# A change to a kernel

A Trainium2 kernel in raw Bass. Each change is traced through the code before it is run; then its result is given, and at the end why.

## The inputs

From the reference program:

~~~python
kernel_name = 'mk_sandwich_d2_jaxref_r4_8460d9'
~~~

The reference program's inputs, by name, type and shape:

~~~text
L0_attn_tokens: float32 [2, 1024, 512]
L0_attn_Wqg: float32 [512, 3072]
L0_attn_Wkv: float32 [512, 3072]
L0_attn_Wo: float32 [2048, 512]
L0_attn_ls_iaw: float32 [16]
L0_attn_ls_hws: float32 [16]
L0_ffn_gate_up_packed: int32 [2816, 64]
L0_ffn_gate_up_scales: float16 [4, 2816]
L0_ffn_down_packed: int32 [512, 176]
L0_ffn_down_scales: float16 [11, 512]
L1_attn_Wq: float32 [512, 512]
L1_attn_Wk: float32 [128, 512]
L1_attn_Wv: float32 [128, 512]
L1_attn_Wo: float32 [512, 512]
L1_ffn_gate_w: float32 [1408, 512]
L1_ffn_up_w: float32 [1408, 512]
L1_ffn_down_w: float32 [512, 1408]
L1_ffn_gate_s: float32 [1408]
L1_ffn_up_s: float32 [1408]
L1_ffn_down_s: float32 [512]
~~~

## The kernel

This version passes the check below. Parts that the changes do not touch are left out, as marked.

~~~python
import math
from collections import namedtuple
from contextlib import ExitStack
import concourse.bass as bass
from concourse import mybir
F32 = mybir.dt.float32
F32R = mybir.dt.float32r
BF16 = mybir.dt.bfloat16
F16 = mybir.dt.float16
I32 = mybir.dt.int32
ALU = mybir.AluOpType
ACT = mybir.ActivationFunctionType
AX = mybir.AxisListType
P = 128
B, N, D = 2, 1024, 512
# ... lines 16 to 20 left out
KI = INTER // P
G1, GS1, HD1 = 8, 4, 16
C1 = D + 2 * G1 * HD1
LN_EPS, RMS_EPS, NORM_EPS = 1e-5, 1e-6, 1e-12
RSQRT_MAGIC = float(0x5F3759DF)
OTHER = 27 * N
PAIRS = ((0, 0), (0, 1), (1, 0))
def place(t):
    return (t + NT // 2) % NT
class Stage:
    def __init__(self, nc, name):
        self.nc, self.name, self.ctx, self.sems = nc, name, ExitStack(), []
    def __enter__(self):
        return self
    def __exit__(self, *e):
        if e[0] is None:
            numbers = sorted(s.num for s in self.sems)
            for i, n in enumerate(numbers):
                if i == 0 or numbers[i - 1] != n - 1:
                    first = n
                if i + 1 == len(numbers) or numbers[i + 1] != n + 1:
                    self.nc.sync.sem_clear(range(first, n + 1))
            self.nc.all_engine_barrier()
        return self.ctx.__exit__(*e)
    def part(self, name):
        p = Stage(self.nc, name)
        p.ctx, p.sems = self.ctx, self.sems
        return p
    def sb(self, name, shape, dt=F32):
        return self.ctx.enter_context(self.nc.sbuf_tensor(f"{self.name}_{name}", shape, dt))
    def ps(self, name, shape=(P, 512), dt=F32):
        return self.ctx.enter_context(self.nc.psum_tensor(f"{self.name}_{name}", list(shape), dt))
    def sem(self, name):
        s = self.ctx.enter_context(self.nc.semaphore(f"{self.name}_{name}"))
        self.sems.append(s)
        return s
class Region:
    def __init__(self, nc, base, tag, lo=0):
        self.nc, self.base, self.tag, self.at = nc, base, tag, lo
    def sb(self, name, shape, dt=F32):
        t = self.nc.alloc_sbuf_tensor_at(f"{self.tag}_{name}", shape, dt, offset=self.base + 4 * self.at)
        self.at += math.prod(shape[1:]) * {F32: 4, F32R: 4, I32: 4, F16: 2}[dt] // 4
        return t
class Extra:
    def sync(self, sp, t):
        pass
    def tensor(self, pe, t):
        pass
    def scalar(self, act, t):
        pass
    def vector(self, dve, t):
        pass
class Chain:
    def __init__(self, eng, sem):
        self.eng, self.sem, self.count, self.base = eng, sem, 0, 0
    def __call__(self, ins):
        self.mark(ins)
        self.settle()
    def mark(self, ins):
        ins.then_inc(self.sem, 1)
        self.count += 1
    def settle(self):
# ... lines 83 to 88 stand in the diff
        link(dve.scalar_tensor_tensor(out=tmp, in0=y, scalar=-0.5, in1=x, op0=ALU.mult, op1=ALU.mult))
        link(dve.tensor_tensor(tmp, tmp, y, ALU.mult))
        link(dve.scalar_tensor_tensor(out=y, in0=tmp, scalar=1.5, in1=y, op0=ALU.add, op1=ALU.mult))
RSQRT_LINKS = 10
_S2 = -(0.5 ** (1 / 3))
_S1 = (-_S2 / 2) ** (1 / 3)
_S0 = -((_S1 / 2) ** (1 / 3))
COLUMN_SCALES = (_S0, _S1, _S2)
COLUMN_MAGIC = RSQRT_MAGIC + math.log2(-_S0) * 2 ** 23 - 2.0 ** 31
def rsqrt_column(link, dve, y, x, tmp):
    link(dve.tensor_scalar(y.bitcast(I32), x.bitcast(I32), -0.5, COLUMN_MAGIC, ALU.mult, ALU.add))
    for scale in COLUMN_SCALES:
        link(dve.scalar_tensor_tensor(out=tmp, in0=x, scalar=y, in1=y, op0=ALU.mult, op1=ALU.mult))
        link(dve.scalar_tensor_tensor(out=y, in0=tmp, scalar=-3 * scale * scale, in1=y, op0=ALU.add, op1=ALU.mult))
COLUMN_LINKS = 7
def copy_scaled(dve, out, in_):
    return dve.tensor_scalar(out, in_, 1.0, None, ALU.mult)
Constants = namedtuple("Constants", "sync gpsimd scalar vector s_ident")
def constants(st, K):
    s_fill, s_ident, s_scal, s_e, s_fillm = (st.sem(n) for n in ("fill", "ident", "scal", "e", "fillm"))
    raw = st.sb("raw", [P, 2, H0])
    def sync(sp):
        for j, name in enumerate(("ls_iaw", "ls_hws")):
            sp.dma_start(raw[:, j, :], K[name].rearrange("(o h) -> o h", o=1).to_broadcast([P, H0])).then_inc(s_scal, 16)
    def gpsimd(pool):
        pool.memset(K["ident"][:], 0.0).then_inc(s_fill, 1)
        pool.wait_ge(s_fill, 1)
        pool.affine_select(out=K["ident"][:], in_=K["ident"][:], compare_op=ALU.not_equal, fill=1.0,
                           base=0, pattern=[[-1, P]], channel_multiplier=1).then_inc(s_ident, 1)
        for name, sign in (("mask_q", 1), ("mask_k", -1)):
            m = K[name]
            pool.memset(m[:], 0.0).then_inc(s_fillm, 1)
            pool.wait_ge(s_fillm, 1 if sign == 1 else 3)
            pool.affine_select(out=m[:], in_=m[:], compare_op=ALU.is_ge, fill=-1.0e30, base=0,
                               pattern=[[-sign, P]], channel_multiplier=sign).then_inc(s_fillm, 1)
    def scalar(act):
        act.wait_ge(s_scal, 32)
        act.activation(K["scal"][:, 0:2, :], raw[:], ACT.Exp).then_inc(s_e, 1)
    def vector(dve):
        dve.wait_ge(s_ident, 1)
        dve.tensor_copy(K["ident_r"][:], K["ident"][:])
        dve.tensor_copy(K["ident_b"][:], K["ident"][:])
        dve.wait_ge(s_fillm, 4)
        dve.tensor_copy(K["mask_x"][0:P // 2, :], K["mask_k"][P // 2:P, :])
        dve.tensor_copy(K["mask_x"][P // 2:P, :], K["mask_k"][0:P // 2, :])
        dve.wait_ge(s_e, 1)
        link = Chain(dve, s_fill)
        link.body(1)
        link(dve.tensor_scalar(K["scal"][:, 2, :], K["scal"][:, 0, :], 1.0, None, ALU.add))
        link(dve.reciprocal(K["scal"][:, 0, :], K["scal"][:, 2, :]))
        link(dve.tensor_scalar(K["scal"][:, 2, :], K["scal"][:, 0, :], -1.0, 1.0, ALU.mult, ALU.add))
    return Constants(sync, gpsimd, scalar, vector, s_ident)
class EnterTokens:
    def __init__(self, st, mem, tr_ps, K, x_in, prefetch=(), slots=6):
        self.SLOTS = slots
        self.K, self.x_in, self.prefetch, self.tr_ps = K, x_in, prefetch, tr_ps
        self.x = [mem.sb(f"x{i}", [P, D]) for i in range(self.SLOTS)]
        self.stats, self.mv = st.sb("stats", [P, NT, 6]), st.sb("mv", [P, NT, 2])
        self.rstd, self.var, self.tmp, self.shift = (st.sb(f"sm{i}", [P, NT]) for i in range(4))
        self.spare = st.sb("spare", [P, 1])
        self.s_load = [st.sem(f"load{t}") for t in range(NT)]
        self.s_stat, self.s_hat, self.s_tr, self.s_dve = st.sem("stat"), st.sem("hat"), st.sem("tr"), st.sem("dve")
# ... lines 151 to 189 left out
    def transposes(self, pe, t):
        pe.wait_ge(self.s_hat, t + 1)
        if t >= len(self.tr_ps):
            pe.wait_ge(self.s_xt_lo, t - len(self.tr_ps) + 1)
        for k in range(KD):
            tr = pe.transpose(self.tr_ps[t % len(self.tr_ps)][:, k * P:(k + 1) * P], self.x[t % self.SLOTS][:, k * P:(k + 1) * P], self.K["ident"][:])
        tr.then_inc(self.s_tr, 1)
    def xt_hi(self, act, t):
        act.wait_ge(self.s_tr, t + 1)
        act.activation(self.K["xT"][0][:, :, t * P:(t + 1) * P], self.tr_ps[t % len(self.tr_ps)][:].rearrange("p (k n) -> p k n", k=KD),
                       ACT.Copy).then_inc(self.s_xt_hi, 1)
    def xt_lo(self, dve, t):
        xT, dst = self.K["xT"], slice(t * P, (t + 1) * P)
        dve.wait_ge(self.s_xt_hi, t + 1)
        dve.tensor_tensor(xT[1][:, :, dst], self.tr_ps[t % len(self.tr_ps)][:].rearrange("p (k n) -> p k n", k=KD),
# ... lines 205 to 207 left out
def finish_tokens(st, mem, K, x_in, x_out, *, kc, src, w, y_ps, tr_ps=None, norm="layer", y_scale=None, more=True, bufs=None, chunks=None,
                  weights=None, w_ready=None, src_ready=None, transpose=None, x_mem=None, hat_mem=None, extra=Extra(), between=None):
    ident, xT = K["ident"], K["xT"]
# ... lines 211 to 248 left out
    def tensor(pe):
        def product(t, c):
# ... lines 251 to 254 left out
            for k in range(a, b):
# ... lines 256 to 259 left out
                for i, j in PAIRS:
                    mm = pe.matmul(y_ps[t % 2][:], part_of(t, c)[i][:, k - a, :], w[j][:, k, :],
                                   start=(k == 0 and (i, j) == PAIRS[0]), stop=(k == kc - 1 and (i, j) == PAIRS[-1]))
            mm.then_inc(s_mm, 1)
        def transposes(t):
# ... lines 265 to 267 left out
            for k in range(KD):
                tr = pe.transpose(tr_ps[t % 2][:, k * P:(k + 1) * P], hat_sb[t % 2][:, k * P:(k + 1) * P], ident[:])
# ... lines 270 to 302 left out
    def scalar(act):
        def xt_hi(t):
            act.wait_ge(s_tr, t + 1)
            act.activation(xT[0][:, :, t * P:(t + 1) * P], tr_ps[t % 2][:].rearrange("p (k n) -> p k n", k=KD),
# ... lines 307 to 342 left out
    def vector(dve):
        link = Chain(dve, s_dve)
        def xt_lo(t):
            dst = slice(t * P, (t + 1) * P)
            dve.wait_ge(s_xt_hi, t + 1)
            dve.tensor_tensor(xT[1][:, :, dst], tr_ps[t % 2][:].rearrange("p (k n) -> p k n", k=KD),
# ... lines 349 to 372 left out
        for t in range(NT):
# ... lines 374 to 386 left out
            y = y_ps[p][:]
# ... lines 388 to 428 left out
def layer0_heads(nc, st, mem, K, Wqg, Wkv, fill_ps, sim_ps, agg_ps, wo, out0, first=None):
    ident, ident_r, xT, scal, oT = K["ident"], K["ident_r"], K["xT"], K["scal"], K["oT"]
    HALF = NT // 2
# ... lines 432 to 499 left out
    def tensor(pe):
# ... lines 501 to 514 left out
                pe.wait_ge(s_free, base + f + 1)
                for t in range(HALF):
                    src = qks[:, half * HALF + t, f // 2, f % 2:f % 2 + 2, :]
                    tr = pe.transpose(fill_ps[(half + f) % 2][:, t * P:(t + 1) * P].bitcast(F32R), src, ident_r[:])
                tr.then_inc(s_fill, 1)
        def transposes_out(n, base):
            pe.wait_ge(s_o, n + 1)
            for f in range(2):
                pe.wait_ge(s_free, base + f + 1)
                for t in range(HALF):
                    tr = pe.transpose(fill_ps[f][:, t * P:(t + 1) * P], osc[:, f * HALF + t, :], ident[:])
                tr.then_inc(s_fill, 1)
        def similar(n, e, j):
            pe.wait_ge(s_aff, NT * n + j + 1)
            if j == HALF and not (isinstance(n, int) and n == 0):
                pe.wait_ge(s_free, fill_base(n, True) + 2)
            for c in range(2):
                out, cols = sim_ps[j % 2][:, c * 512:(c + 1) * 512], slice(c * 512, (c + 1) * 512)
                pe.matmul(out, k_hl[:, j * P:(j + 1) * P], q_hl[e][:, cols], start=True, stop=False)
                mm = pe.matmul(out, k_hl[:, j * P:(j + 1) * P], q_lh[e][:, cols], start=False, stop=True)
            mm.then_inc(s_sim, 1)
        def aggregate(n, e, j):
            if j == 0:
                pe.wait_ge(s_agg, n + 1)
                pe.wait_ge(s_vn, n + 1)
            pe.wait_ge(s_attn, NT * n + j + 3)
            for t in range(NT):
                mm = pe.matmul(agg_ps[:, t, :], attn[j % 2][:, t * P:(t + 1) * P], vn[e][:, j, :],
                               start=(j == 0 and t % HALF == 0), stop=(j == NT - 1), skip_group_check=True)
            mm.then_inc(s_core, 1)
        def turn(n, e, before, after, more):
            base = fill_base(n, before)
            out_base = base + (NT if after else 0)
            qk_base = base + NT + (OUT if before else 0)
            for j in range(NT):
                if after and j < 4:
                    project(n + 1, 2 * j, base)
                    project(n + 1, 2 * j + 1, base)
                if before and j == 4:
                    transposes_out(n - 1, out_base)
                if after and j == 5:
                    transposes_qk(n + 1, 0, qk_base, (0, 1))
                if j < NT - 2:
                    similar(n, e, j + 2)
                if after and j == 5:
                    transposes_qk(n + 1, 0, qk_base, (2,))
                if after and j == NT - 1:
                    transposes_qk(n + 1, 1, qk_base + 3, (0, 1))
                aggregate(n, e, j)
            if after:
                pe.wait_ge(s_free, qk_base + 5 + 2)
                similar(n + 1, 1 - e, 0)
                transposes_qk(n + 1, 1, qk_base + 3, (2,))
                similar(n + 1, 1 - e, 1)
        if first:
            consts, enter = first
            pe.wait_ge(consts.s_ident, 1)
            for t in range(HALF):
                enter.transposes(pe, t)
            for j in range(NT):
                for t in {4: (4, 5), 5: (6,), 6: (7,)}.get(j, ()):
                    enter.transposes(pe, t)
# ... lines 577 to 585 stand in the diff
        similar(0, 0, 1)
        run_turns(pe, turn)
    def transposes_last(pe):
        base = fill_base(H0 - 1, True) + OUT
        pe.wait_ge(s_o, H0)
        for f in range(2):
            pe.wait_ge(s_free, base + f + 1)
            for t in range(HALF):
                tr = pe.transpose(fill_ps[f][:, t * P:(t + 1) * P], osc[:, f * HALF + t, :], ident[:])
            tr.then_inc(s_fill, 1)
    def scalar(act):
        act.sem_inc(s_free, 2)
        act.sem_inc(s_aff, 2)
        act.sem_inc(s_agg, 1)
        def weights_hi(n):
            act.wait_ge(s_wraw, 48 * n + 48)
            act.activation(w[0][:], (K["w_raw"] if isinstance(n, int) and n == 0 else w_raw)[:], ACT.Copy).then_inc(s_whi, 1)
        def read_projected(n, j, base):
            if j == 0 and not (isinstance(n, int) and n == 0):
                act.wait_ge(s_vn, n)
            act.wait_ge(s_fill, base + j + 1)
            act.activation(qkvg[:, j, :], fill_ps[j % 2][:, 0:W3], ACT.Copy).then_inc(s_free, 1)
        def squares(n, half, base):
            act.wait_ge(s_free, base + (half + 1) * HALF + 2)
            act.wait_ge(s_sums, 2 * n + half + 1)
            act.activation(sq[:].rearrange("p t a d -> p t (a d)"), qkvg[:, half * HALF:(half + 1) * HALF, 0:SG],
                           ACT.Square).then_inc(s_sq, 1)
        def read_qk(e, half, base, fs=(0, 1, 2)):
            cols = slice(half * 512, (half + 1) * 512)
            for f in fs:
                dst = (q_hl[e], q_lh[e], k_hl)[f]
                act.wait_ge(s_fill, base + f + 1)
                act.activation(dst[:, cols], fill_ps[(half + f) % 2][:], ACT.Copy).then_inc(s_free, 1)
        def read_out(n, base):
            for f in range(2):
                act.wait_ge(s_fill, base + f + 1)
                act.activation(oT[:, f * HALF:(f + 1) * HALF, bass.ds(n, 1), :].rearrange("p t a n -> p t (a n)"),
                               fill_ps[f][:].rearrange("p (t n) -> p t n", t=HALF), ACT.Copy).then_inc(s_free, 1)
        def affinity(n, e, j):
            act.wait_ge(s_sim, NT * n + j + 1)
            act.wait_ge(s_attn, NT * n + j + 1)
            if j == 0:
                act.wait_ge(s_hc, n + 1)
            act.activation(aff[j % 2][:], sim_ps[j % 2][:], ACT.Relu, bias=hc[e][:, 2:3]).then_inc(s_aff, 1)
        def gate_tanh(e):
            act.activation(gate[e][:], qkvg[:, :, SG:W3], ACT.Tanh, scale=0.5).then_inc(s_th, 1)
        def gate_final(n, e):
            act.wait_ge(s_silu, n + 1)
            act.activation(gate[e][:], gate[e][:], ACT.Tanh, scale=0.5).then_inc(s_gate, 1)
        def sums_out(n):
            act.wait_ge(s_core, NT * n + NT + 2)
            act.activation(agg[:], agg_ps[:], ACT.Copy).then_inc(s_agg, 1)
            act.wait_ge(s_agg, n + 2)
            act.activation(osc[:], agg[:], ACT.Square).then_inc(s_asq, 1)
        def norm_tanh(n):
            act.wait_ge(s_n, n + 1)
            act.activation(e_tn[:], e_n[:], ACT.Tanh).then_inc(s_tn, 1)
        def wo_hi(j):
            if j == 1:
                act.wait_ge(s_vn, H0)
                act.wait_ge(s_core, NT * (H0 - 1) + 2)
            if j == 6:
# ... lines 648 to 959 left out
    def __init__(self, st, mem, K, W, gu_ps, hT, wd, x_ready=None, sil_mem=None, flip=0):
# ... lines 961 to 1065 left out
        for before in ("gu", "down"):
# ... lines 1067 to 1245 left out
def layer1_heads(nc, st, mem, late, K, qkv_proj, down, fill_ps, p1_ps, p2_ps, sum_ps):
    ident, ident_r, ident_b, mask_q, mask_k, mask_x = (K[x] for x in ("ident", "ident_r", "ident_b", "mask_q", "mask_k", "mask_x"))
    qkv, ctx = K["qkv"], K["ctx"]
    HALF, BANKS, RING, LAG, TRIPLE = NT // 2, 3, 6, 4, 3
    ROWS, MROW, PAIR = 64, 3 * HD1, 2
    ex = [[mem.sb(f"ex{c}{j}", [P, 512]) for j in range(GS1)] for c in range(RING)]
    qa = [mem.sb(f"qa{e}", [P, NT, PAIR, P], F32R) for e in range(2)]
    ka = [mem.sb(f"ka{e}", [P, NT, P], F32R) for e in range(2)]
    va = [mem.sb(f"va{e}", [P, NT, 32]) for e in range(2)]
    qt = [[late.sb(f"qt{e}{p}", [P, N], F32R) for p in range(PAIR)] for e in range(TRIPLE)]
    kt = [late.sb(f"kt{e}", [P, N], F32R) for e in range(TRIPLE)]
    mx = [mem.sb(f"mx{p}", [P, 2, NT, 2]) for p in range(PAIR)]
# ... lines 1258 to 1264 left out
    s_p1, s_max, s_mq = st.sem("p1"), st.sem("max"), st.sem("mq")
    s_p2, s_exp, s_av, s_sum = st.sem("p2"), st.sem("exp"), st.sem("av"), st.sem("sum")
    s_dve, s_pool = st.sem("dve"), st.sem("pool")
    P1 = []
    for i in range(NT):
        for lo in range(0, (i + 1) * P, 512):
            used = min(512, (i + 1) * P - lo)
            P1.append((i, lo, max(used, 256), used))
# ... lines 1273 to 1278 left out
    SLOTS, NP1 = len(P2), len(P1)
# ... lines 1280 to 1286 left out
    assert STEPS == PAIR * NP1
    def weigh_at(n):
        return [s for s in range(SLOTS) if LAST[s] + 3 == n]
    def fills(g):
# ... lines 1291 to 1293 left out
        if g + 1 < G1:
# ... lines 1295 to 1297 left out
        if g + 2 < G1:
# ... lines 1299 to 1301 left out
    EARLY = 4
    TAIL = [(0, "o", G1 - 1, 0, 0), (0, "o", G1 - 1, 0, 1)]
    FILLED, FREED, AT = {}, {}, [0, 0]
    for x in FIRST + [y for g in range(-1, G1) for y in fills(g)] + TAIL:
# ... lines 1306 to 1309 left out
    def tensor(pe):
        pe.sem_inc(s_av, RING)
        def fill(x):
            _, kind, g, p, h = x
# ... lines 1314 to 1317 left out
            if kind == "m":
                pe.wait_ge(s_mq, PAIR * g + p + 1)
# ... lines 1320 to 1324 left out
            for t in range(HALF):
                tile, cols = h * HALF + t, slice(t * P, (t + 1) * P)
                if kind == "k":
                    tr = pe.transpose(fill_ps[:, cols].bitcast(F32R), ka[g % 2][:, place(tile), :], ident_r[:])
                elif kind == "o":
                    tr = pe.transpose(fill_ps[:, cols], sums[:, tile * P:(tile + 1) * P], ident[:])
                else:
                    tr = pe.transpose(fill_ps[:, cols].bitcast(F32R), qa[g % 2][:, place(tile), p, :], ident_r[:])
            tr.then_inc(s_fill, 1)
        def pass1(g, p, c):
            i, lo, n, used = P1[c]
            if c == 0:
                pe.wait_ge(*FREED["q", g, p, 0 if g == 0 and p == 0 else 1])
            if c == EARLY and g == 0 and p == 0:
                pe.wait_ge(*FREED["q", 0, 0, 1])
            for h in range(2):
                at = 2 * (NP1 * (PAIR * g + p) + c) + h
                rows = slice(ROWS * h, ROWS * h + MROW)
                pe.wait_ge(s_max, at + 1)
                mm = pe.matmul(p1_ps[at % BANKS][:, 0:n], qt[g % TRIPLE][p][rows, i * P:(i + 1) * P],
                               kt[g % TRIPLE][rows, lo:lo + n], start=True, stop=True)
                mm.then_inc(s_p1, 1)
        def pass2(g, n):
            s, p = ORDER[n]
            h2, k, lo, first = P2[s]
            diag = k * P - h2 * 512
            if s == 0:
                pe.wait_ge(*FREED["m", g, p, 0])
            if s == HALF:
                pe.wait_ge(*FREED["m", g, p, 1])
            if diag >= 0:
                for h in range(2):
                    at = 2 * (STEPS * g + n) + h
                    rows = slice(ROWS * h, ROWS * h + ROWS)
                    pe.wait_ge(s_exp, at + 1)
                    for half, masks in enumerate((mask_x, mask_k) if h else (mask_k, mask_x)):
                        pe.matmul(p2_ps[at % BANKS][half * ROWS:(half + 1) * ROWS, diag:diag + P], ident_b[rows, rows], masks[rows, :],
                                  start=True, stop=False, skip_group_check=True)
            for h in range(2):
                at = 2 * (STEPS * g + n) + h
                rows = slice(ROWS * h, ROWS * h + ROWS)
                pe.wait_ge(s_exp, at + 1)
                pe.matmul(p2_ps[at % BANKS][:, lo:512], kt[g % TRIPLE][rows, k * P:(k + 1) * P],
                          qt[g % TRIPLE][p][rows, h2 * 512 + lo:(h2 + 1) * 512], start=(diag < 0), stop=True,
                          skip_group_check=True).then_inc(s_p2, 1)
        def weigh(g, s):
            h, k, lo, first = P2[s]
            if k == 0:
                pe.wait_ge(s_sum, 2 * g + h + 1)
            if s == 0:
                pe.wait_ge(s_va, g + 2)
            pe.wait_ge(s_exp, 2 * (STEPS * g + LAST[s]) + 2 + BANKS)
            for j in range(GS1):
                mm = pe.matmul(sum_ps[32 * j:32 * j + 32, first:512], va[g % 2][:, place(k), :],
                               ex[s % RING][j][:, first:512], start=(k == 0), stop=(s in (HALF - 1, SLOTS - 1)))
            mm.then_inc(s_av, 1)
        def turn(g):
            todo = fills(g)
            for n in range(STEPS):
                for x in todo:
                    if x[0] == n:
                        fill(x)
                if g >= 0:
# ... lines 1388 to 1393 stand in the diff
                if g >= 1:
                    for s in weigh_at(n + STEPS):
                        weigh(g - 1, s)
        qkv_proj.project(pe, 5)
        for x in FIRST:
            fill(x)
        pe.wait_ge(down.s_xt_lo, NT)
        pass1(0, 0, 0)
        pass1(0, 0, 1)
        qkv_proj.project(pe, 6)
        pass1(0, 0, 2)
        pass1(0, 0, 3)
        qkv_proj.project(pe, 7)
        for g in range(-1, G1):
            turn(g)
# ... lines 1409 to 1414 stand in the diff
        act.sem_inc(s_exp, BANKS)
        act.sem_inc(s_sum, 1)
        def read_fill(x):
            _, kind, g, p, h = x
            act.wait_ge(s_fill, FILLED[x[1:]])
            cols = slice(h * 512, (h + 1) * 512)
            dst = kt[g % TRIPLE] if kind == "k" else qt[g % TRIPLE][p]
            act.activation(dst[:, cols], fill_ps[:], ACT.Copy).then_inc(s_free, 1)
        def exps(g, n):
            s, p = ORDER[n]
            h2, k, lo, first = P2[s]
            for h in range(2):
                at = 2 * (STEPS * g + n) + h
                act.wait_ge(s_p2, at + 1)
                act.wait_ge(s_av, SLOTS * g + s + 1)
                act.activation(ex[s % RING][2 * p + h][:, first:512], p2_ps[at % BANKS][:, first:512], ACT.Exp,
                               scale=HD1 ** -0.5).then_inc(s_exp, 1)
        def sums_out(g, h):
            act.wait_ge(s_av, SLOTS * g + (HALF if h == 0 else SLOTS) + RING)
            if g >= 1:
                act.wait_ge(s_fill, FILLED["o", g - 1, 0, h])
            act.activation(sums[:, h * 512:(h + 1) * 512], sum_ps[:], ACT.Copy).then_inc(s_sum, 1)
        def turn(g):
            todo = fills(g)
            for n in range(STEPS):
                for x in todo:
                    if x[0] == n and x[1] != "o":
                        read_fill(x)
                if g >= 1 and n == 3:
                    sums_out(g - 1, 1)
                if g >= 0 and n == LAST[HALF - 1] + 4:
                    sums_out(g, 0)
                if g >= 0:
                    exps(g, n)
        qkv_proj.read_q(act, 5)
        for p in range(2):
            act.wait_ge(down.s_store[p], 16 * (NT // 2))
        for x in FIRST:
            read_fill(x)
        qkv_proj.read_q(act, 6)
        qkv_proj.read_q(act, 7)
        for g in range(-1, G1):
            turn(g)
        sums_out(G1 - 1, 1)
    def gpsimd(pool):
        link = Chain(pool, s_pool)
        def pads():
            pool.wait_ge(down.s_lhs_lo, 2 * NT)
            for e in range(2):
                spare = ka[e][:].rearrange("p t (h r) -> p t h r", h=2)
                link(pool.memset(spare[:, :, :, MROW:ROWS].bitcast(F32), 0.0))
                link(pool.memset(spare[:, :, :, MROW:MROW + 2].bitcast(F32), -1.0))
                link(pool.memset(qa[e][:].rearrange("p t a (h r) -> p (t a h) r", h=2)[:, :, MROW:ROWS].bitcast(F32), 0.0))
                link(pool.memset(va[e][:], 0.0))
                link(pool.memset(va[e][:, :, HD1:HD1 + 1], 1.0))
        def build(g, tiles):
            ks = qkv[:, tiles, D + g * HD1:D + (g + 1) * HD1].unsqueeze(2).to_broadcast([P, tiles.stop - tiles.start, 2, HD1])
            vs = qkv[:, tiles, D + G1 * HD1 + g * HD1:D + G1 * HD1 + (g + 1) * HD1]
            qs = qkv[:, tiles, g * GS1 * HD1:(g + 1) * GS1 * HD1].rearrange("p t (j d) -> p t j d", j=GS1)
            k2 = ka[g % 2][:, tiles, :].rearrange("p t (h r) -> p t h r", h=2)
            q4 = qa[g % 2][:, tiles].rearrange("p t a (h r) -> p t (a h) r", h=2)
            part = [slice(i * HD1, (i + 1) * HD1) for i in range(3)]
# ... lines 1477 to 1490 left out
        for g in range(1, G1):
# ... lines 1492 to 1494 left out
    def vector(dve):
        link = Chain(dve, s_dve)
        dve.sem_inc(s_max, BANKS)
        qkv_proj.read_kv(dve, 4)
        for p in range(PAIR):
# ... lines 1500 to 1502 left out
        def maxima(g, p, c):
            i, lo, n, used = P1[c]
            for h in range(2):
                at = 2 * (NP1 * (PAIR * g + p) + c) + h
                dve.wait_ge(s_p1, at + 1)
                scores, best = p1_ps[at % BANKS][:, 0:used], mx[p][:, h, place(i), lo // 512:lo // 512 + 1]
                if i * P < lo + used:
                    dve.tensor_tensor_reduce(out=scores, in0=scores, in1=causal[:, 512 - used:512], scale=1.0, scalar=-3.0e38,
                                             op0=ALU.add, op1=ALU.max, accum_out=best).then_inc(s_max, 1)
                else:
                    dve.tensor_reduce(best, scores, AX.X, ALU.max).then_inc(s_max, 1)
            if c == NP1 - 1:
                q2 = qa[g % 2][:, :, p, :].rearrange("p t (h r) -> p h t r", h=2)
                dve.wait_ge(s_max, 2 * NP1 * (PAIR * g + p + 1) + BANKS)
# ... lines 1517 to 1519 left out
                dve.wait_ge(s_mq, PAIR * g + p + 1)
        def output(x):
            _, _, g, _, h = x
# ... lines 1523 to 1528 left out
        def turn(g):
            todo = fills(g)
            for n in range(STEPS):
# ... lines 1532 to 1534 left out
                if g + 1 < G1 and (g >= 0 or n >= EARLY):
                    maxima(g + 1, n // NP1, n % NP1)
# ... lines 1537 to 1542 left out
        qkv_proj.read_kv(dve, 7)
        for g in range(-1, G1):
            turn(g)
        for x in TAIL:
            output(x)
    return tensor, scalar, gpsimd, vector
class OutTokens:
    def __init__(self, st, K, x_in, x_out, ctx, chi, clo, w, weights, y_ps, tr_ps, x_sb, gu):
        self.K, self.x_in, self.x_out, self.ctx, self.chi, self.clo = K, x_in, x_out, ctx, chi, clo
        self.w, self.weights, self.y_ps, self.tr_ps, self.u, self.gu = w, weights, y_ps, tr_ps, x_sb, gu
        self.new = [st.sb(f"new{i}", [P, D]) for i in range(2)]
        self.spare = st.sb("spare", [P, 1])
        self.stats, self.mv = st.sb("stats", [P, NT, 6]), [st.sb(f"mv{i}", [P, NT, 2]) for i in range(2)]
        self.rstd, self.shift = ([st.sb(f"{x}{i}", [P, NT]) for i in range(2)] for x in ("rstd", "shift"))
        self.var, self.tmp = st.sb("var", [P, NT]), st.sb("tmp", [P, NT])
        self.s_load, self.s_store = [st.sem(f"load{t}") for t in range(NT)], [st.sem(f"store{p}") for p in range(2)]
        self.s_ctr, self.s_chi, self.s_clo, self.s_mm = (st.sem(x) for x in ("ctr", "chi", "clo", "mm"))
        self.s_u, self.s_new, self.s_stat, self.s_hat = (st.sem(x) for x in ("u", "new", "stat", "hat"))
        self.s_tr, self.s_xt_hi, self.s_xt_lo, self.s_dve = (st.sem(x) for x in ("tr", "xt_hi", "xt_lo", "dve"))
    def sync(self, sp):
        def load(t):
            sp.dma_start(self.u[t][:], self.x_in(t)).then_inc(self.s_load[t], 16)
        self.weights.load(sp)
        for t in range(NT // 2):
            load(t)
        self.gu.load_gu(sp, 0)
        self.gu.W.load_constants(sp)
        for t in range(NT // 2, NT):
            load(t)
        self.gu.load_gu(sp, 1)
        for t in range(NT):
            sp.wait_ge(self.s_new, t + 1)
            sp.dma_start(self.x_out(t), self.new[t % 2][:]).then_inc(self.s_store[t % 2], 16)
    def stored(self, sp):
        for p in range(2):
            sp.wait_ge(self.s_store[p], 16 * (NT // 2))
    def tensor(self, pe):
        def ctx_transposes(t):
            if t >= 2:
                pe.wait_ge(self.s_clo, t - 1)
            for k in range(KD):
                tr = pe.transpose(self.tr_ps[t % 2][:, k * P:(k + 1) * P], self.ctx[:, t, k * P:(k + 1) * P], self.K["ident"][:])
            tr.then_inc(self.s_ctr, 1)
        def product(t):
            pe.wait_ge(self.s_clo, t + 1)
            if t >= len(self.y_ps):
                pe.wait_ge(self.s_u, t - len(self.y_ps) + 1)
            for k in range(KD):
                if t == 0:
                    self.weights.ready(pe, k)
                for i, j in PAIRS:
                    mm = pe.matmul(self.y_ps[t % len(self.y_ps)][:], (self.chi, self.clo)[i][:, k, t * P:(t + 1) * P], self.w[j][:, k, :],
                                   start=(k == 0 and (i, j) == PAIRS[0]), stop=(k == KD - 1 and (i, j) == PAIRS[-1]))
            mm.then_inc(self.s_mm, 1)
        def transposes(t):
            pe.wait_ge(self.s_hat, t + 1)
            if t < 2:
                pe.wait_ge(self.s_clo, NT - 1 + t)
            else:
                pe.wait_ge(self.s_xt_lo, t - 1)
            for k in range(KD):
                tr = pe.transpose(self.tr_ps[t % 2][:, k * P:(k + 1) * P], self.u[t][:, k * P:(k + 1) * P], self.K["ident"][:])
# ... lines 1605 to 1610 stand in the diff
            transposes(t)
        pe.wait_ge(self.s_u, 4)
        self.gu.item(pe, 0)
        pe.wait_ge(self.s_u, 6)
        self.gu.item(pe, 1)
        for t in range(NT // 2, NT):
            transposes(t)
    def scalar(self, act):
        def ctx_hi(t):
            act.wait_ge(self.s_ctr, t + 1)
            act.activation(self.chi[:, :, t * P:(t + 1) * P], self.tr_ps[t % 2][:].rearrange("p (k n) -> p k n", k=KD), ACT.Copy).then_inc(self.s_chi, 1)
        def new(t):
            act.wait_ge(self.s_u, t + 1)
            if t >= 2:
                act.wait_ge(self.s_store[t % 2], 16 * (t // 2))
            act.activation(self.new[t % 2][:], self.u[t][:], ACT.Identity, bias=self.shift[0][:, t:t + 1]).then_inc(self.s_new, 1)
        def hat(t):
            act.wait_ge(self.s_stat, 2 * t // NT + 1)
            act.wait_ge(self.s_new, t + 1)
            act.activation(self.u[t][:], self.u[t][:], ACT.Identity, bias=self.shift[1][:, t:t + 1], scale=self.rstd[1][:, t:t + 1]).then_inc(self.s_hat, 1)
        def xt_hi(t):
            act.wait_ge(self.s_tr, t + 1)
            act.activation(self.K["xT"][0][:, :, t * P:(t + 1) * P], self.tr_ps[t % 2][:].rearrange("p (k n) -> p k n", k=KD),
                           ACT.Copy).then_inc(self.s_xt_hi, 1)
        def batch(half):
            lo = half * NT // 2
            hat(lo)
            hat(lo + 1)
            for t in range(lo, lo + 4):
                xt_hi(t)
                if t + 2 < lo + 4:
                    hat(t + 2)
        for t in range(4):
            ctx_hi(t)
        self.weights.split_hi(act)
        for t in range(4, NT):
            ctx_hi(t)
        self.gu.hi_gu(act, 0)
        for t in range(4):
            new(t)
        self.gu.hi_gu(act, 1)
        batch(0)
        self.gu.silu(act, 0)
        for t in range(4, NT):
            new(t)
        batch(1)
    def vector(self, dve):
        link = Chain(dve, self.s_dve)
        def ctx_lo(t):
            cols = slice(t * P, (t + 1) * P)
            dve.wait_ge(self.s_chi, t + 1)
            dve.tensor_tensor(self.clo[:, :, cols], self.tr_ps[t % 2][:].rearrange("p (k n) -> p k n", k=KD),
                              self.chi[:, :, cols].bitcast(F32), ALU.subtract).then_inc(self.s_clo, 1)
        def xt_lo(t):
            xT, cols = self.K["xT"], slice(t * P, (t + 1) * P)
            dve.wait_ge(self.s_xt_hi, t + 1)
            dve.tensor_tensor(xT[1][:, :, cols], self.tr_ps[t % 2][:].rearrange("p (k n) -> p k n", k=KD),
                              xT[0][:, :, cols].bitcast(F32), ALU.subtract).then_inc(self.s_xt_lo, 1)
        def y_stats(t):
            dve.wait_ge(self.s_mm, t + 1)
            link.mark(dve.bn_stats(self.stats[:, t, :], self.y_ps[t % len(self.y_ps)][:]))
        def root(half, which):
# ... lines 1673 to 1684 left out
        def finish(half):
            lo = half * NT // 2
            root(half, 0)
            for t in range(lo, lo + 4):
                dve.wait_ge(self.s_load[t], 16)
                dve.scalar_tensor_tensor(out=self.u[t][:], in0=self.y_ps[t % len(self.y_ps)][:], scalar=self.rstd[0][:, t:t + 1], in1=self.u[t][:],
# ... lines 1691 to 1719 left out
def program(nc, T, out, stages=99):
    ctx = ExitStack()
    with ctx:
        def sb(name, shape, dt=F32):
            return ctx.enter_context(nc.sbuf_tensor(name, shape, dt))
        K = {"ident": sb("ident", [P, P]), "ident_r": sb("ident_r", [P, P], F32R), "ident_b": sb("ident_b", [P, P], BF16),
# ... lines 1726 to 1729 left out
        X = nc.sbuf_base - 4 * H0 * N
# ... lines 1731 to 1739 left out
        for b in range(B):
            tag = "ab"[b]
            first_head = head_weights(K["w_raw"], T["Wqg"], T["Wkv"], 0)
            with Stage(nc, "layer0" + tag) as st:
# ... lines 1744 to 1747 left out
                agg_ps = heads_st.ps("agg_ps", (P, NT, DV))
                y_ps = [sim_ps[0][:, i * D:(i + 1) * D] for i in range(2)]
                tr_ps = [sim_ps[1][:, i * D:(i + 1) * D] for i in range(2)]
                gu_ps = [[x[:] for x in fill_ps], [agg_ps[:, i * NT // 2:(i + 1) * NT // 2, :].rearrange("p t d -> p (t d)") for i in range(2)]]
# ... lines 1752 to 1772 left out
                out0 = finish_tokens(out_st, None, K, tile_of(x0, b), tile_of(mid[0], b), kc=H0, src=K["oT"], w=(wo_hi, wo_lo),
                                     y_ps=y_ps, tr_ps=tr_ps, bufs=(lhs, x_sb, new_sb, hat_sb, u_sb), chunks=((0, 8), (8, 15), (15, 16)),
# ... lines 1775 to 1778 left out
                if b == 0:
                    consts = constants(st.part("const"), K)
                    enter = EnterTokens(st.part("ina"), at(16384, "ina"), [*y_ps, *tr_ps], K, tile_of(x0, 0), first_head, slots=NT)
                    first = consts, enter
                heads = layer0_heads(nc, heads_st, at(0, "heads0"), K, T["Wqg"], T["Wkv"], fill_ps, sim_ps, agg_ps, wo, out0, first)
# ... lines 1784 to 1786 left out
                down = finish_tokens(down_st, at(low.at, "down0", X), K, tile_of(mid[0], b), tile_of(mid[1], b), kc=KI, src=hT, w=wd, norm="rms",
                                     y_ps=y_ps, tr_ps=tr_ps, w_ready=gu.down_ready, src_ready=gu.h_ready, extra=qkv)
                late = Region(nc, X, "heads1" + tag, LATE)
                heads1 = layer1_heads(nc, late_st, at(0, "heads1"), late, K, qkv, down, y_ps[0], [y_ps[1], *tr_ps], [*gu_ps[1], gu_ps[0][0]], gu_ps[0][1])
# ... lines 1791 to 1796 left out
                with nc.Block() as block:
                    @block.sync
                    def _(sp):
# ... lines 1800 to 1806 left out
                    def _(pe):
# ... lines 1808 to 1813 left out
                    def _(act):
# ... lines 1815 to 1817 left out
                        down.scalar(act)
                        heads1[1](act)
                    @block.vector
                    def _(dve):
                        heads.vector(dve)
                        out0.vector(dve)
                        gu.vector(dve, begun=1, last=first_lo)
                        down.vector(dve)
                        heads1[3](dve)
                    @block.gpsimd
                    def _(pool):
                        if b == 0:
                            consts.gpsimd(pool)
                        heads1[2](pool)
            with Stage(nc, "ffn1" + tag) as st:
                out_st, gu_st, down_st = st.part("out1" + tag), st.part("gu1" + tag), st.part("down1" + tag)
                gu_ps = [[gu_st.ps(f"gu{c}{a}") for a in range(2)] for c in range(2)]
                y_ps, tr_ps = [out_st.ps(f"y{i}") for i in range(2)], [out_st.ps(f"tr{i}") for i in range(2)]
                wd = [down_st.sb(f"wd{i}", [P, KI, D], F32R) for i in range(2)]
                out_st.sb("shared", [P, 14 * D])
                shared = nc.sbuf_base - 4 * 14 * D
                mem = Region(nc, shared, "out1" + tag)
                w = [mem.sb(f"wo{i}", [P, KD, D], F32R) for i in range(2)]
                weights = SplitWeights(out_st, w, T["Wo1"].rearrange("(k p) c -> p k c", p=P), KD, D, mem=mem)
                chi = Region(nc, X, "out1" + tag, 4 * N).sb("chi", [P, KD, N], F32R)
                clo = Region(nc, X, "out1" + tag, 8 * N).sb("clo", [P, KD, N], F32R)
                x_sb = [Region(nc, X, "out1" + tag, 12 * N + i * D).sb(f"x{i}", [P, D]) for i in range(NT)]
                W = PlainWeights(gu_st, T["gate1"], T["up1"], T["down1"], T["gate_s"], T["up_s"])
                hT = Region(nc, X, "gu1" + tag).sb("hT", [P, KI, N])
                gu = GateUp(gu_st, gu_st, K, W, gu_ps, hT, wd, lambda pe, c: pe.wait_ge(out1.s_xt_lo, (c + 1) * NT // 2), flip=1)
                out1 = OutTokens(out_st, K, tile_of(mid[1], b), tile_of(mid[2], b), K["ctx"], chi, clo, w, weights,
                                 [*y_ps, *gu_ps[1], *gu_ps[0]], tr_ps, x_sb, gu)
                ds, s_ds = down_st.sb("down_s", [P, D]), down_st.sem("ds")
                if b + 1 < B:
                    enter = EnterTokens(st.part("in" + "ab"[b + 1]), Region(nc, X, "in" + "ab"[b + 1], SPARE), tr_ps, K, tile_of(x0, b + 1), first_head, slots=NT)
                    ahead = EnterAhead(enter)
                else:
                    enter, ahead = None, Extra()
                down = finish_tokens(down_st, Region(nc, shared, "down1" + tag), K, tile_of(mid[2], b), tile_of(x4, b), kc=KI, src=hT, w=wd, more=False,
                                     y_ps=y_ps, y_scale=(ds, s_ds, gu.sil[0][:]), w_ready=gu.down_ready, src_ready=gu.h_ready, extra=ahead)
                def first_hi(act):
                    down.split_hi(act, 0, 0)
                    down.split_hi(act, 0, 1)
                def first_lo(dve):
                    down.split_lo(dve, 0, 0)
                    down.split_lo(dve, 0, 1)
                with nc.Block() as block:
                    @block.sync
                    def _(sp):
                        out1.sync(sp)
                        sp.dma_start(ds[:], T["down_s"].unsqueeze(0).to_broadcast([P, D])).then_inc(s_ds, 16)
                        if enter:
                            sp.wait_ge(out1.s_tr, NT)
                            ahead.load(sp)
                        gu.sync(sp, begun=2)
                        out1.stored(sp)
                        down.sync(sp)
                        down.stored(sp)
                        if enter:
                            enter.fetched(sp)
                    @block.tensor
                    def _(pe):
# ... lines 1880 to 1885 stand in the diff
                        gu.scalar(act, begun=1, last=first_hi, between=ahead.normalised if enter else None)
                        down.scalar(act)
                    @block.vector
                    def _(dve):
                        out1.vector(dve)
                        gu.vector(dve, begun=1, last=first_lo, between=ahead.moments if enter else None)
                        down.vector(dve)
_IN = ["tokens", "Wqg", "Wkv", "Wo0", "ls_iaw", "ls_hws", "gu_words", "gu_scales", "down_words", "down_scales", "shift",
       "Wqkv1", "Wo1", "gate1", "up1", "down1", "gate_s", "up_s", "down_s"]
def layout(i):
    import numpy as np
    c = np.ascontiguousarray
    return {
        "tokens": i["L0_attn_tokens"], "Wqg": i["L0_attn_Wqg"], "Wkv": i["L0_attn_Wkv"], "Wo0": i["L0_attn_Wo"],
        "ls_iaw": i["L0_attn_ls_iaw"], "ls_hws": i["L0_attn_ls_hws"],
        "gu_words": c(i["L0_ffn_gate_up_packed"].T.reshape(KD, 16, 2, KI, P).transpose(3, 1, 0, 2, 4)).reshape(KI, 16, KD * 2 * P),
        "gu_scales": c(i["L0_ffn_gate_up_scales"].reshape(KD, 2, KI, P).transpose(2, 0, 1, 3)).reshape(KI, KD * 2 * P),
        "down_words": c(i["L0_ffn_down_packed"].T), "down_scales": i["L0_ffn_down_scales"],
        "shift": np.array([[28 - 4 * (p % 8)] for p in range(P)], np.int32),
        "Wqkv1": c(np.concatenate([i["L1_attn_Wq"], i["L1_attn_Wk"], i["L1_attn_Wv"]], axis=0).T),
        "Wo1": c(i["L1_attn_Wo"].T), "gate1": c(i["L1_ffn_gate_w"].T), "up1": c(i["L1_ffn_up_w"].T),
        "down1": c(i["L1_ffn_down_w"].T), "gate_s": c(i["L1_ffn_gate_s"].reshape(KI, P).T), "up_s": c(i["L1_ffn_up_s"].reshape(KI, P).T), "down_s": i["L1_ffn_down_s"],
    }
def kernel(**inputs):
    import numpy as np
    import concourse.bacc as bacc
    from concourse.bass_utils import run_bass_kernel_spmd
    nc = bacc.Bacc("TRN2", target_bir_lowering=False, num_devices=1)
    arrays = layout({k: np.asarray(v) for k, v in inputs.items()})
    T = {k: nc.dram_tensor(f"in_{k}", arrays[k].shape, mybir.dt.from_np(arrays[k].dtype), kind="ExternalInput").ap() for k in _IN}
    out = nc.dram_tensor("out_x", (B, N, D), F32, kind="ExternalOutput").ap()
    program(nc, T, out)
    r = run_bass_kernel_spmd(nc, [{f"in_{k}": arrays[k] for k in _IN}], core_ids=[0])
    return r.results[0]["out_x"]
~~~

## The check

Each version is built for the chip and then run in the instruction-level simulator with its race detector on. The run must end, and the outputs must be finite and agree with the reference within bounds. A version can fail by a data race, a semaphore race, a deadlock, NaN or inf, wrong values, a read of memory that it has not written, or a refusal by the build. The simulator fills memory that was never written with NaN and refuses most reads of bytes that still belong to an earlier tile. The race detector takes semaphore waits and drains, with what follows from them, as order. Queue order serves between TensorE's matmuls and transposes, except in the row-tile case below; on another engine it does not order a compute instruction's write after an earlier compute instruction's read, whatever the distance. It also counts as data races, when nothing orders them, two engines on one PSUM bank and 32-partition quadrant, reads included; two matmuls from different row tiles of one tiling mode into one bank and quadrant; and two Pool instructions in which different Q7 cores both read or both write the same 16 partitions, the cores being counted from each operand's start partition. A wait on an engine's compute instruction covers its earlier compute instructions. Most reads of SBUF or PSUM bytes last written under another tensor's name are refused, padding included.

## Change 1, to the kernel above

~~~diff
--- before.py
+++ after.py
@@ -83,6 +83,9 @@
         self.eng.wait_ge(self.sem, self.base + self.count)
     def body(self, base):
         self.base, self.count = base, 0
+def stir(pe, out, ident, n):
+    for _ in range(n):
+        pe.matmul(out, ident[:], ident[:], start=True, stop=True)
 def rsqrt(link, dve, y, x, tmp):
     link(dve.tensor_scalar(y.bitcast(I32), x.bitcast(I32), -0.5, RSQRT_MAGIC, ALU.mult, ALU.add))
     for _ in range(3):
@@ -577,9 +580,12 @@
                 pe.wait_ge(enter.s_xt_lo, j + 1)
                 project(0, j, 0)
         else:
+            stir(pe, agg_ps[:, 0, :], ident, 6)
             for j in range(NT):
                 project(0, j, 0)
+        stir(pe, agg_ps[:, 0, :], ident, 6)
         transposes_qk(0, 0, NT)
+        stir(pe, agg_ps[:, 0, :], ident, 12)
         transposes_qk(0, 1, NT + 3)
         pe.wait_ge(s_free, PREP + 2)
         similar(0, 0, 0)
@@ -1388,6 +1394,10 @@
                     pass2(g, n)
                 if g + 1 < G1 and (g >= 0 or n >= EARLY):
                     pass1(g + 1, n // NP1, n % NP1)
+                if g < 0 and n >= EARLY + 2:
+                    stir(pe, sum_ps[:, 0:P], ident, P1[n % NP1][3] // P + 1)
+                if g + 1 == G1:
+                    stir(pe, p1_ps[0][:, 0:P], ident, 1)
                 if g >= 0:
                     for s in weigh_at(n):
                         weigh(g, s)
@@ -1409,6 +1419,7 @@
         for n in range(3):
             for s in weigh_at(n + STEPS):
                 weigh(G1 - 1, s)
+        stir(pe, p1_ps[0][:, 0:P], ident, 4)
         for x in TAIL:
             fill(x)
     def scalar(act):
@@ -1605,6 +1616,7 @@
             tr.then_inc(self.s_tr, 1)
         for t in range(NT):
             ctx_transposes(t)
+            stir(pe, self.y_ps[-1][:, 0:P], self.K["ident"], 2)
         for t in range(NT):
             product(t)
         for t in range(NT // 2):
@@ -1880,6 +1892,8 @@
                         out1.tensor(pe)
                         gu.tensor(pe, begun=2)
                         down.tensor(pe)
+                        if enter:
+                            stir(pe, tr_ps[0][:, 0:P], K["ident"], 30)
                     @block.scalar
                     def _(act):
                         out1.scalar(act)
~~~

### Trace

1. The diff in order.
 - `stir` is new: n matmuls of `ident` by `ident` into a given 128-column slice, each with `start=True, stop=True`.
 - layer0 heads: stirs of 6, 6 and 12 into `agg_ps[:, 0, :]`, around the first projections and `transposes_qk(0, 0, NT)`.
 - layer1 turn: for g = -1 and n >= 6, a stir into `sum_ps[:, 0:P]`; for g = 7, one stir per n into `p1_ps[0][:, 0:P]`.
 - layer1 tail: 4 stirs into `p1_ps[0]` before `TAIL`.
 - OutTokens: 2 stirs per ctx transpose into `self.y_ps[-1][:, 0:P]`.
 - ffn1 end: 30 stirs into `tr_ps[0][:, 0:P]`, only when `enter` exists.
 No semaphore changes.

2. Operands. `ident` is F32 [128,128] in SBUF, both operands have K=128, and the output is 128 fp32 columns, 512 bytes, inside one bank. TensorE reads SBUF and writes fp32 to PSUM. `agg_ps` is (P, NT, DV), and four tiles are rearranged as one `gu_ps` entry used as a 512-column bank, so DV = 128 fits. Legal everywhere.

3. Is `ident` written before the first stir? For b = 0, `pe.wait_ge(consts.s_ident, 1)` precedes all of it. For b = 1 and in the ffn1 stage, `all_engine_barrier()` lies between. Closed.

4. layer0 `agg_ps`. Does a stir leave accumulate bits that spoil `aggregate`? It sets bits for columns 0..127 of the first bank. The first aggregate uses `start=(j == 0 and t % HALF == 0)`, and by the Trainium skill's PSUM page a first matmul clears the bits of the whole 2 KiB bank in the quadrants written. t=0 therefore clears, and t=1..3 overwrite. The only printed heads reader is `sums_out`, after `s_core`; the gate/up uses come later in the stage. The stirs are outside `run_turns`. Closed by that start flag.

5. `sum_ps` in turn(-1). It is `gu_ps[0][1]`. The projections 5..7 may use the same banks (their lines are left out). Can `read_q(act, 7)` or `read_kv(dve, 7)` still be reading at n = 6?
 - P1 has one entry for i = 0..3 and two for i = 4..7, so NP1 = 12. At n = 6, c = 6, at = 12 and 13, and the wait is `s_max >= 14`. With the initial 3, eleven maxima are done, indices 0..10. Index 8 is c = 4, issued in the DVE turn after `qkv_proj.read_kv(dve, 7)`. That covers the DVE read.
 - `if c == EARLY and g == 0 and p == 0` waits for `FREED["q", 0, 0, 1]`. That fill needs token tiles 4..7, so it cannot stand in FIRST, which precedes projections 6 and 7. Its ACT read follows `read_q(act, 7)`. That covers ACT, as far as the printed lines show.
 - The later `weigh` begins with `start=(k == 0)` in each column tile, clearing the bits. Row tiles are all 128 rows. `P1[..][3]` is `used`, so the count is 2 to 5.
 The bound EARLY + 2 holds.

6. `p1_ps[0]` in turn(7). Is the last reader of this bank finished before the stir at n = 0?
 - Pass 1 makes 2*12*16 = 384 writes, at = 0..383. BANKS = 3, so bank 0 is last used by at = 381, which is (7, 1, c = 10, h = 1).
 - The last pass1 in turn(6), n = 23, waits for `s_max >= 384` at at = 383. Subtracting the 3 given at the start, 381 maxima are complete: indices 0..380. Index 381, the `scores` read of `p1_ps[0]`, is one beyond.
 - In the passing code bank 0 would only be written again behind a wait of 385. `pass1` is skipped at g = 7, so that wait never comes.

7. Does another PE wait before that stir cover it?
 - `pass2(7, 0)` waits for `s_exp >= 337` (at = 336). ACT's exps wait on `s_p2` and `s_av`, neither from DVE.
 - If ORDER[0] is slot 0, p = 0, it waits for `FREED["m", 7, 0, 0]`, which follows `s_mq >= 15`, the mark after maxima of (7, 0), index 359.
 - `s_mq >= 16`, used by fill ("m", 7, 1, h), covers index 381. Those maxima end at n = 23 of turn(6), so that fill belongs to turn(7). Its step number is in left-out lines, as is ORDER. LAG = 4 with RING = 6 suggests that p = 0 runs four slots ahead, giving the p = 1 fill a place after n = 0. A fill at n = 0 would close this; otherwise the stir at n = 0 is open.
 - The weigh at turn(6), n = 23 waits on `s_exp`, with `s_sum` or `s_va` only in some slots; none is a DVE maximum.

8. Consequence of 7 if open: TensorE writes columns 0..127 of a bank while DVE may write or read `scores` in place in the same bank and quadrants, a data race and a bank conflict. The 4 tail stirs come after `pass2` on p = 1, which needed s_mq 16, so they are ordered.

9. OutTokens. `y_ps` has six entries, and [-1] is `gu_ps[0][1]`. Before `product(5)` nobody reads it in this stage, and product(5) opens with `start` at k = 0. PE queue order covers the writes. `gu.item` follows later. Closed.

10. `tr_ps[0]` at the end of ffn1, b = 0. `EnterTokens` gets `tr_ps` with two banks. Tile 6 is the last in bank 0, read by ACT `xt_hi(6)` and DVE `xt_lo(6)`. `transposes(7)` waits for `s_xt_lo >= 7 - 2 + 1 = 6`, covering tiles 0..5 only. Is there a later wait for 7? `down.tensor` and EnterAhead are left out. If tile 7's transposes come with the last product, no printed wait covers tile 6, and the 30 stirs write a bank being read. A trailing down product could close it, but none is visible.

11. Weighing. Values are safe: every stir lands where a later `start` clears, or where nobody reads afterwards. No semaphore or deadlock change arises. Two places, steps 6 and 10, place a write one reader short of the waits the passing code relied on; each depends on unseen placement. The earlier on the machine is `p1_ps[0]` at g = 7, n = 0. The forecast is a data race, with moderate confidence.

Verdict before the run: it fails with a data race (chance of passing: 39 in 100).

### Result

The version failed with a data race.

~~~text
PsumBankConflict: PSUM bank conflict (core 0): PE WRITE(heads0a_sim0) and the earlier DVE READ(heads0a_sim0) both use PSUM bank 3, partitions 0-31, and nothing orders them: the earlier instruction is DVE instruction #2331 and engine PE is only synchronized with DVE instructions through #2330.
Prior Instruction I-13056 : DVE TensorReduce wait:S[heads1a_p1]>=382 out=[dt.float32@heads1a_mx1_174_set+22:[[32, 128], [1, 1]]] in=[dt.float32@heads0a_sim0_set+512:[[1024, 128], [1, 512]]] op=AluOpType.max axis=AxisListType.X  update:S[heads1a_max]++1
Current Instruction I-7003 :  PE Matmult out=[dt.float32@heads0a_sim0_set+512:[[1024, 128], [1, 128]]] in=[dt.float32@ident_set:[[128, 128], [1, 128]], dt.float32@ident_set:[[128, 128], [1, 128]]] start_tensor_calc=True stop_tensor_calc=True tile_size=(128, 128) tile_position=(0, 0) 
~~~

## Trying a fix

Step 6 found it. The DVE TensorReduce waiting for `heads1a_p1` >= 382 is maxima index 381, reading `p1_ps[0]` (`sim0` at column 512, bank 3). PE must wait for `s_max` 385. Step 10's `tr_ps[0]` likely has the same slip; `s_xt_lo` 7 covers tile 6.

~~~diff
--- before.py
+++ after.py
@@ -1398,4 +1398,6 @@
                     stir(pe, sum_ps[:, 0:P], ident, P1[n % NP1][3] // P + 1)
                 if g + 1 == G1:
+                    if n == 0:
+                        pe.wait_ge(s_max, 2 * NP1 * PAIR * G1 + 1)
                     stir(pe, p1_ps[0][:, 0:P], ident, 1)
                 if g >= 0:
@@ -1894,4 +1896,5 @@
                         down.tensor(pe)
                         if enter:
+                            pe.wait_ge(enter.s_xt_lo, NT - 1)
                             stir(pe, tr_ps[0][:, 0:P], K["ident"], 30)
                     @block.scalar
~~~

`2 * NP1 * PAIR * G1 + 1` is 385: three initial counts and indices 0 to 381, the last user of bank 0. The total reaches 387, so the wait can end. `s_xt_lo` >= 7 covers tile 6, with its ACT read through `s_xt_hi`. The remaining risk is that the left-out EnterAhead lines finish fewer than seven tiles in this stage, or that a later stir meets an unseen reader. Neither seems likely. Chance of passing: 88 in 100.

The patched version passed the check.

The run confirms that the wait for 385 orders the stirs after index 381; the patched version was not run on a chip. It cures the fault and keeps every stir, but at n = 0 of g = 7 PE can no longer run ahead of that maximum. The `s_xt_lo` hunk rests on a guess at left-out `down.tensor` and `EnterAhead` lines. Its need is not proven and it may be redundant order.

## Why change 1 failed

The rule that decides the case is the check's own: two engines on one PSUM bank and quadrant need an order, reads included. Before the change, `pass1` gave it, since each new write to a ring bank waited for its last maximum; after the last `pass1` in turn(6), no printed line of the layer1 heads wrote bank slot 0 again. The Trainium skill's PSUM page says that a TensorE write meeting a VectorE read there raises `PSUM_COLLISION` and spoils the read. A chip is harmed whenever the timing lets them meet.

The trace in hindsight. The forecast of a data race was right. Step 6 decided it: "Index 381, the `scores` read of `p1_ps[0]`, is one beyond".

Step 8 is false in "DVE may write or read `scores` in place": index 381 has i = 7, lo = 0, used = 512, and 896 < 512 fails, so it is a `tensor_reduce` that only reads. Step 11 is false in "Values are safe": if the stir at g = 7 lands before that reduce, the reduce reads the stir's product in columns 0..127 in place of the scores.

Step 7 guessed from `LAG` and `RING` where the "m" fills of p = 1 fall; `ORDER` and `fills` are left out. The message shows that nothing before the blamed stir covered the reduce. Step 10 rested on unseen `down.tensor` lines, and the failing run stopped before that place. The patched version adds a wait there, so its pass does not settle that doubt. Step 5's bound is kept in the patched version.

To carry over. When filler matmuls reuse a PSUM bank after its producer loop has ended, subtract the semaphore's initial credit from the last wait: with BANKS given in advance, that wait proves BANKS fewer reads, and the last read of the reused bank must be covered by some wait before the filler. That wait may be one that already stands, as the `s_mq` wait of the p = 1 fill is for the tail stirs; if none stands, add one.
